# GpSimd constant setup ahead of the bag-index split, in the embedding-bag and MLP kernel

A Trainium2 kernel in raw Bass, reviewed for correctness before it was run.

## The reference

~~~python
import numpy as np
import jax
import jax.numpy as jnp
def _softmax(x, axis=-1):
    return jax.nn.softmax(x, axis=axis)
def _gelu(x):
    return jax.nn.gelu(x, approximate=True)
def _silu(x):
    return jax.nn.silu(x)
def _sigmoid(x):
    return jax.nn.sigmoid(x)
def _layernorm(x, axis=-1, eps=1e-05):
    m = jnp.mean(x, axis=axis, keepdims=True)
    v = jnp.var(x, axis=axis, keepdims=True)
    return (x - m) / jnp.sqrt(v + eps)
def _scatter_add(tgt, idx, src, axis=0):
    return tgt.at[idx].add(src)
def _segment_sum(src, seg, n):
    return jax.ops.segment_sum(src, seg, n)
kernel_name = 'mk_rec_standalone_d1_rec_r8_f362c4'
def setup_inputs(seed: int=0):
    np.random.seed(seed)
    _w = jnp.asarray
    def _rec_inputs():
        import jax
        import jax.numpy as jnp
        _rk = jax.random.key(seed)
        r_dense_features = -0.000520686 + 1.00062 * jax.random.normal(jax.random.fold_in(_rk, 1), (512, 512), jnp.float32)
        r_sparse_features = jax.random.randint(jax.random.fold_in(_rk, 2), (26, 512, 50), 0, 12500, jnp.int32)
        return (r_dense_features, r_sparse_features)
    r_dense_features, r_sparse_features = _rec_inputs()
    def _L0_rec_setup():
        import jax, jax.numpy as jnp
        import numpy as np
        NUM_TABLES = 26
        NUM_EMB = 12500
        EMB_DIM = 64
        DENSE_DIM = 512
        BATCH = 512
        BAG = 50
        HIDDEN_OUT = 512
        def _mlp(x, w1, b1, w2, b2):
            h = jax.nn.relu(x @ w1.T + b1)
            return jax.nn.relu(h @ w2.T + b2)
        key = jax.random.key(seed)
        ks = jax.random.split(key, 12)
        dense_features = jax.random.normal(ks[0], (BATCH, DENSE_DIM), dtype=jnp.float32)
        sparse_features = jax.random.randint(ks[1], (NUM_TABLES, BATCH, BAG), 0, NUM_EMB, dtype=jnp.int64)
        emb_tables = jax.random.normal(ks[2], (NUM_TABLES, NUM_EMB, EMB_DIM), dtype=jnp.float32) * 0.01
        d_w1 = jax.random.normal(ks[3], (DENSE_DIM, DENSE_DIM), dtype=jnp.float32) * (1.0 / np.sqrt(DENSE_DIM))
        d_b1 = jnp.zeros((DENSE_DIM,), dtype=jnp.float32)
        d_w2 = jax.random.normal(ks[4], (EMB_DIM, DENSE_DIM), dtype=jnp.float32) * (1.0 / np.sqrt(DENSE_DIM))
        d_b2 = jnp.zeros((EMB_DIM,), dtype=jnp.float32)
        feat_dim = EMB_DIM * NUM_TABLES + EMB_DIM
        o_w1 = jax.random.normal(ks[5], (HIDDEN_OUT, feat_dim), dtype=jnp.float32) * (1.0 / np.sqrt(feat_dim))
        o_b1 = jnp.zeros((HIDDEN_OUT,), dtype=jnp.float32)
        o_w2 = jax.random.normal(ks[6], (1, HIDDEN_OUT), dtype=jnp.float32) * (1.0 / np.sqrt(HIDDEN_OUT))
        o_b2 = jnp.zeros((1,), dtype=jnp.float32)
        return dict(dense_features=dense_features, sparse_features=sparse_features, emb_tables=emb_tables, d_w1=d_w1, d_b1=d_b1, d_w2=d_w2, d_b2=d_b2, o_w1=o_w1, o_b1=o_b1, o_w2=o_w2, o_b2=o_b2)
    _L0_rec_all = _L0_rec_setup()
    _L0_rec_in = {k: v for k, v in _L0_rec_all.items() if k in ('emb_tables', 'd_w1', 'd_b1', 'd_w2', 'd_b2', 'o_w1', 'o_b1', 'o_w2', 'o_b2')}
    del _L0_rec_all
    return {'r_dense_features': r_dense_features, 'r_sparse_features': r_sparse_features, 'L0_rec_emb_tables': _L0_rec_in['emb_tables'], 'L0_rec_d_w1': _L0_rec_in['d_w1'], 'L0_rec_d_b1': _L0_rec_in['d_b1'], 'L0_rec_d_w2': _L0_rec_in['d_w2'], 'L0_rec_d_b2': _L0_rec_in['d_b2'], 'L0_rec_o_w1': _L0_rec_in['o_w1'], 'L0_rec_o_b1': _L0_rec_in['o_b1'], 'L0_rec_o_w2': _L0_rec_in['o_w2'], 'L0_rec_o_b2': _L0_rec_in['o_b2']}
def reference(r_dense_features, r_sparse_features, L0_rec_emb_tables, L0_rec_d_w1, L0_rec_d_b1, L0_rec_d_w2, L0_rec_d_b2, L0_rec_o_w1, L0_rec_o_b1, L0_rec_o_w2, L0_rec_o_b2):
    import jax
    import jax.numpy as jnp
    def _L0_rec_ref(dense_features, sparse_features, emb_tables, d_w1, d_b1, d_w2, d_b2, o_w1, o_b1, o_w2, o_b2):
        import jax, jax.numpy as jnp
        import numpy as np
        NUM_TABLES = 26
        NUM_EMB = 12500
        EMB_DIM = 64
        DENSE_DIM = 512
        BATCH = 512
        BAG = 50
        HIDDEN_OUT = 512
        def _mlp(x, w1, b1, w2, b2):
            h = jax.nn.relu(x @ w1.T + b1)
            return jax.nn.relu(h @ w2.T + b2)
        dense_x = _mlp(dense_features, d_w1, d_b1, d_w2, d_b2)
        pooled = jax.vmap(lambda tbl, idx: jnp.take(tbl, idx, axis=0).sum(axis=1))(emb_tables, sparse_features)
        B = dense_features.shape[0]
        emb_x = jnp.transpose(pooled, (1, 0, 2)).reshape(B, -1)
        features = jnp.concatenate([dense_x, emb_x], axis=1)
        logits = _mlp(features, o_w1, o_b1, o_w2, o_b2)
        return logits
    y = _L0_rec_ref(r_dense_features, r_sparse_features, L0_rec_emb_tables, L0_rec_d_w1, L0_rec_d_b1, L0_rec_d_w2, L0_rec_d_b2, L0_rec_o_w1, L0_rec_o_b1, L0_rec_o_w2, L0_rec_o_b2)
    return y
_drawn_inputs = setup_inputs
def setup_inputs(seed=0):
    import zlib
    import numpy as np
    out = dict(_drawn_inputs(seed))
    spreads = {'L0_rec_d_b1': (0.0, 0.1), 'L0_rec_d_b2': (0.0, 0.1), 'L0_rec_o_b1': (0.0, 0.1)}
    factors = {}
    for name, (base, spread) in spreads.items():
        noise = np.random.default_rng([zlib.crc32(name.encode()), seed]).standard_normal(out[name].shape)
        drawn = base * np.exp(spread * noise) if base else spread * noise
        out[name] = jnp.asarray(drawn.astype(out[name].dtype))
    for name, factor in factors.items():
        out[name] = (out[name] * factor).astype(out[name].dtype)
    return out
~~~

## The kernel before

This version failed with a data race:

~~~text
RaceCondition: Single-core race (core 0)
READ(inverse_rows) without proper synchronization with prior op WRITE(inverse_rows) which is Pool instruction #9, but this READ is only synchronized with Pool instructions through #7.
Prior Instruction I-133 :  PL Memset out=[dt.float32@inverse_rows_set:[[1, 128], [1, 1]]] mode=Const constant=1009200901 
Current Instruction I-137 :  PL TensorTensor wait:S[index_loaded0]>=16 out=[dt.float32@quotient_set:[[256, 128], [1, 256]]] in=[dt.float32@bag_index0_set:[[256, 128], [1, 256]], dt.float32@inverse_rows_set:[[1, 128], [0, 256]]] op=AluOpType.mult 
~~~

~~~python
from contextlib import ExitStack
import concourse.bass as bass
from concourse import mybir
def embedding_bag_mlp_program(nc, dense_T, bag_index, tables, d_w1T, d_b1, d_w2T, d_b2,
                              o_w1T, o_b1, o_w2T, o_b2, logits):
    fp32, bf16 = mybir.dt.float32, mybir.dt.bfloat16
    ALU = mybir.AluOpType
    ACT = mybir.ActivationFunctionType
    AX = mybir.AxisListType
    P = 128
    T, V, E = tables.shape
    DD, B = dense_T.shape
    HID = o_w1T.shape[1]
    BAG = 50
    ROWS = -(-V // P)
    LAST = V - (P - 1) * ROWS
    HALF = P // 2
    SLOT = P
    NSLOT = B // SLOT
    PAIRS = SLOT // 2
    GROUP = 512 // ROWS
    CHUNK = 2 * GROUP
    GROUPS = [(q, min(GROUP, PAIRS - q)) for q in range(0, PAIRS, GROUP)]
    CHUNKS = [(q, min(CHUNK, PAIRS - q)) for q in range(0, PAIRS, CHUNK)]
    NC, NG = len(CHUNKS), len(GROUPS)
    AHEAD = 2
    PIECES = 7
    PW = ROWS // PIECES * E
    PIECE_AT = {(1, 1): 0, (1, 4): 1, (2, 0): 2, (2, 3): 3, (2, 5): 4, (3, 1): 5, (3, 4): 6}
    MAGIC = 1.5 * 2.0 ** 23
    KD, KH, KF = DD // P, HID // P, T * E // P
    assert ROWS % PIECES == 0 and T % 2 == 0 and NSLOT % 2 == 0 and NSLOT * NC % 2 == 0
    assert NSLOT * NG % 2 == 0 and BAG <= HALF
    ctx = ExitStack()
    with ctx:
        def sb(name, shape, dt):
            return ctx.enter_context(nc.sbuf_tensor(name, shape, dt))
        def pb(name, shape, dt=fp32):
            return ctx.enter_context(nc.psum_tensor(name, shape, dt))
        def sem(name):
            return ctx.enter_context(nc.semaphore(name))
        tab = [sb(f"table{i}", [P, ROWS * E], fp32) for i in range(2)]
        res = [sb(f"residual{i}", [P, ROWS * E], fp32) for i in range(2)]
        counts = [sb(f"counts{i}", [P, SLOT * ROWS], bf16) for i in range(2)]
        oh_hi = [sb(f"onehot_hi{i}", [P, CHUNK, P], bf16) for i in range(2)]
        oh_lo = [sb(f"onehot_lo{i}", [P, CHUNK, ROWS], bf16) for i in range(2)]
        pooled = sb("pooled", [P, NSLOT * T * E], fp32)
        idx = [sb(f"bag_index{i}", [P, B // 2], fp32) for i in range(2)]
        hi2 = [sb(f"hi_twice{i}", [P, B // 2, 2], bf16) for i in range(2)]
        lo2 = [sb(f"lo_twice{i}", [P, B // 2, 2], bf16) for i in range(2)]
        quot, hi_f = (sb(n, [P, B // 2], fp32) for n in ("quotient", "hi_float"))
        inv_rows = sb("inverse_rows", [P, 1], fp32)
        ramp = sb("ramp", [P, P], bf16)
        ident = sb("ident", [P, P], fp32)
        part_sum = sb("part_sum", [P, E], fp32)
        dense_x = sb("dense_x", [E, B], fp32)
        b_d1 = sb("bias_d1", [P, KH], fp32)
        b_d2 = sb("bias_d2", [E, 1], fp32)
        b_o1 = sb("bias_o1", [P, KH], fp32)
        b_o2 = sb("bias_o2", [1, 1], fp32)
        w_o2 = sb("weight_o2", [P, KH], fp32)
        out_row = hi_f[0:1, :], quot[0:1, :]
        parts = [x[:, :].bitcast(bf16) for x in tab]
        parts_h = [x.rearrange("p (w h) -> p w h", h=2) for x in parts]
        res_h = [x[:, :].bitcast(bf16).rearrange("p (w h) -> p w h", h=2) for x in res]
        pooled_s = pooled[:, :].rearrange("p (s f) -> p s f", s=NSLOT)
        xT = res[1][:, 0:KD * B].rearrange("p (k n) -> p k n", k=KD)
        w_d1 = res[1][:, KD * B:KD * (B + HID)].rearrange("p (k n) -> p k n", k=KD)
        w_d2 = res[1][:, KD * (B + HID):KD * (B + HID) + KH * E].rearrange("p (k n) -> p k n", k=KH)
        h_d = pooled[:, 0:KH * B].rearrange("p (k n) -> p k n", k=KH)
        KW = (ROWS * E) // HID
        w_a = tab[0][:, 0:KW * HID].rearrange("p (k n) -> p k n", k=KW)
        w_b = res[0][:, 0:(KF - KW) * HID].rearrange("p (k n) -> p k n", k=KF - KW)
        w_dense = res[0][0:E, (KF - KW) * HID:(KF - KW + 1) * HID]
        h_o = res[1][:, 0:KH * B].rearrange("p (k n) -> p k n", k=KH)
        KC = (KF + 1) // 2
        feat = [counts[k // KC][:, :].bitcast(fp32)[:, (k % KC) * B:(k % KC + 1) * B] for k in range(KF)]
        w_feat = [w_a[:, k, :] if k < KW else w_b[:, k - KW, :] for k in range(KF)]
        ps_cnt = [pb(f"ps_counts{i}", [P, 2, 512]) for i in range(2)]
        ps_acc = [pb(f"ps_pooled{i}", [P, 512]) for i in range(2)]
        ps_mlp = [pb(f"ps_mlp{i}", [P, 512]) for i in range(2)]
        constants = sem("constants")
        tails_zero = sem("tails_zero")
        table_loaded = [sem(f"table_loaded{i}") for i in range(2)]
        index_loaded = [sem(f"index_loaded{i}") for i in range(2)]
        index_split = sem("index_split")
        onehot_ready = sem("onehot_ready")
        group_ready = sem("group_ready")
        counts_ready = sem("counts_ready")
        residual_ready = sem("residual_ready")
        parts_ready = sem("parts_ready")
        slot_done = sem("slot_done")
        reduced = sem("reduced")
        acc_free = sem("acc_free")
        dense_loaded = sem("dense_loaded")
        weights_loaded = sem("weights_loaded")
        mlp_ready = sem("mlp_ready")
        mlp_used = sem("mlp_used")
        feat_ready = sem("feat_ready")
        feat_used = [sem(f"feat_used{i}") for i in range(2)]
        out_stored = sem("out_stored")
        GT, CT = NSLOT * NG, NSLOT * NC
        LOADS = 3 * 16
        LOOPS = T // 2 - 1
        def groups_before(s, c):
            return s * NG + min(2 * c, NG)
        block = ctx.enter_context(nc.Block())
        @block.sync
        def _(sp):
            def load_table(t, i):
                for p0, p1 in ((0, 112), (112, P - 1)):
                    sp.dma_start(tab[i][p0:p1, :],
                                 tables[t, p0 * ROWS:p1 * ROWS, :].rearrange("(p r) e -> p (r e)", r=ROWS)
                                 ).then_inc(table_loaded[i], 16)
                sp.dma_start(tab[i][P - 1:P, 0:LAST * E],
                             tables[t, (P - 1) * ROWS:V, :].rearrange("(p r) e -> p (r e)", p=1)
                             ).then_inc(table_loaded[i], 16)
            sp.wait_ge(tails_zero, 2)
            load_table(0, 0)
            with nc.allow_non_contiguous_dma(reason="bias columns, once"):
                for dst, src in ((xT, dense_T.rearrange("(k p) n -> p k n", p=P)),
                                 (w_d1, d_w1T.rearrange("(k p) n -> p k n", p=P)),
                                 (w_d2, d_w2T.rearrange("(k p) n -> p k n", p=P)),
                                 (b_d1[:, :], d_b1.rearrange("(k p) -> p k", p=P)),
                                 (b_d2[:, :], d_b2.rearrange("(p n) -> p n", n=1)),
                                 (b_o1[:, :], o_b1.rearrange("(k p) -> p k", p=P)),
                                 (b_o2[:, :], o_b2.rearrange("(p n) -> p n", n=1)),
                                 (w_o2[:, :], o_w2T.rearrange("(k p) n -> p (k n)", p=P))):
                    sp.dma_start(dst, src).then_inc(dense_loaded, 16)
            def during(t, i):
                sp.wait_ge(slot_done, t * NSLOT)
                load_table(t + 1, 1 - i)
            with sp.Fori(0, LOOPS) as u:
                during(u * 2, 0)
                during(u * 2 + 1, 1)
            sp.wait_ge(slot_done, (T - 2) * NSLOT)
            load_table(T - 1, 1)
            sp.wait_ge(slot_done, (T - 1) * NSLOT)
            for dst, src in ((w_a, o_w1T[E:E + KW * P, :].rearrange("(k p) n -> p k n", p=P)),
                             (w_b, o_w1T[E + KW * P:, :].rearrange("(k p) n -> p k n", p=P)),
                             (w_dense, o_w1T[0:E, :])):
                sp.dma_start(dst, src).then_inc(weights_loaded, 16)
            sp.wait_ge(mlp_used, 2 * KH + 3)
            for h in range(2):
                sp.dma_start(logits[h * (B // 2):(h + 1) * (B // 2), :].rearrange("b n -> n b"), out_row[h]
                             ).then_inc(out_stored, 16)
            sp.wait_ge(out_stored, 32)
        @block.gpsimd
        def _(pool):
            nc.gpsimd.iota(ramp[:, :], pattern=[[1, P]], base=0, channel_multiplier=0,
                           allow_small_or_imprecise_dtypes=True).then_inc(constants, 1)
            nc.gpsimd.memset(ident[:, :], 0.0).then_inc(constants, 1)
            pool.wait_ge(constants, 2)
            nc.gpsimd.affine_select(out=ident[:, :], in_=ident[:, :], compare_op=ALU.not_equal, fill=1.0,
                                    base=0, pattern=[[-1, P]], channel_multiplier=1).then_inc(constants, 1)
            nc.gpsimd.memset(inv_rows[:, :], 1.0 / ROWS)
            def load_index(t, i):
                pool.dma_start(idx[i][:, :], bag_index[t, :, :]).then_inc(index_loaded[i], 16)
            def split_index(t, i, turn, load):
                two = [P, B // 2, 2]
                pool.wait_ge(index_loaded[i], turn * 16 + 16)
                nc.gpsimd.tensor_tensor(quot[:, :], idx[i][:, :], inv_rows[:, :].broadcast_to([P, B // 2]), ALU.mult)
                pool.drain()
                nc.gpsimd.tensor_scalar(hi_f[:, :], quot[:, :], -(ROWS - 1) / (2.0 * ROWS), None, ALU.add)
                pool.drain()
                nc.gpsimd.tensor_scalar(quot[:, :], hi_f[:, :], MAGIC, None, ALU.add)
                pool.drain()
                nc.gpsimd.tensor_scalar(hi_f[:, :], quot[:, :], -MAGIC, None, ALU.add)
                pool.drain()
                nc.gpsimd.tensor_scalar(quot[:, :], hi_f[:, :], -float(ROWS), None, ALU.mult)
                pool.drain()
                if not (isinstance(t, int) and t < 2):
                    pool.wait_ge(onehot_ready, t * CT - CT)
                nc.gpsimd.tensor_tensor(lo2[i][:, :, :], idx[i][:, :].unsqueeze(2).broadcast_to(two),
                                        quot[:, :].unsqueeze(2).broadcast_to(two), ALU.add
                                        ).then_inc(index_split, 1)
                nc.gpsimd.tensor_copy(hi2[i][:, :, :], hi_f[:, :].unsqueeze(2).broadcast_to(two)
                                      ).then_inc(index_split, 1)
                pool.drain()
                if load:
                    load_index(t + 2, i)
            load_index(0, 0)
            load_index(1, 1)
            split_index(0, 0, 0, True)
            split_index(1, 1, 0, True)
            with pool.Fori(1, LOOPS) as u:
                split_index(u * 2, 0, u, True)
                split_index(u * 2 + 1, 1, u, True)
            split_index(T - 2, 0, LOOPS, False)
            split_index(T - 1, 1, LOOPS, False)
        @block.vector
        def _(dve):
            def onehots(t, i, n):
                k, c = divmod(n, NC)
                q0, m = CHUNKS[c]
                if n == 0:
                    dve.wait_ge(index_split, t * 2 + 2)
                if n >= 2 or not isinstance(t, int) or t >= 1:
                    dve.wait_ge(group_ready, t * GT + groups_before(*divmod(n - 1, NC)))
                col = k * PAIRS + q0
                for dst, src, w in ((oh_hi[n % 2], hi2[i], P), (oh_lo[n % 2], lo2[i], ROWS)):
                    shape = [P, m, w // 2, 2]
                    last = nc.vector.tensor_tensor(
                        dst[:, 0:m, :].rearrange("p m (w two) -> p m w two", two=2),
                        src[:, col:col + m, :].unsqueeze(2).broadcast_to(shape),
                        ramp[:, 0:w].rearrange("p (w two) -> p w two", two=2).unsqueeze(1).broadcast_to(shape),
                        ALU.is_equal)
                last.then_inc(onehot_ready, 1)
            def residual(t, i, x, turn):
                if x == 0:
                    dve.wait_ge(table_loaded[i], turn * LOADS + LOADS)
                w = slice(x * PW, (x + 1) * PW)
                nc.vector.tensor_tensor(res[i][:, w], tab[i][:, w], parts_h[i][:, w, 1], ALU.subtract
                                        ).then_inc(residual_ready, 1)
            def last_part(t, i, x):
                w = slice(x * PW, (x + 1) * PW)
                dve.wait_ge(residual_ready, t * PIECES + x + 1)
                nc.vector.tensor_tensor(parts_h[i][:, w, 0], res[i][:, w], res_h[i][:, w, 1], ALU.subtract
                                        ).then_inc(parts_ready, 1)
            def pool_slot(t, k):
                s = t * NSLOT + k
                acc = ps_acc[k % 2]
                dve.wait_ge(slot_done, s + 1)
                nc.vector.tensor_reduce(part_sum[:, :], acc[:, 0:2 * E].rearrange("p (e h) -> p e h", h=2),
                                        AX.X, ALU.add).then_inc(reduced, 1)
                dve.wait_ge(reduced, s + 1)
                nc.vector.tensor_tensor(pooled_s[:, k, bass.ds(t * E, E)], part_sum[:, :], acc[:, 2 * E:3 * E],
                                        ALU.add).then_inc(acc_free, 1)
            def table(t, i, turn_next, last):
                for k in range(NSLOT):
                    for p in range(NC):
                        n = (k + 1) * NC + AHEAD + p
                        x = None if last else PIECE_AT.get((k, p))
                        if x is not None:
                            residual(t + 1, 1 - i, x, turn_next)
                        if n < CT:
                            onehots(t, i, n)
                        elif not last:
                            onehots(t + 1, 1 - i, n - CT)
                        if x is not None:
                            last_part(t + 1, 1 - i, x)
                    pool_slot(t, k)
            nc.vector.memset(part_sum[:, :], 0.0).then_inc(acc_free, 2)
            for i in range(2):
                nc.vector.memset(tab[i][96:P, LAST * E:], 0.0).then_inc(tails_zero, 1)
            dve.wait_ge(constants, 1)
            for n in range(NC + AHEAD):
                onehots(0, 0, n)
                if n >= AHEAD:
                    residual(0, 0, n - AHEAD, 0)
                    last_part(0, 0, n - AHEAD)
            dve.wait_ge(mlp_used, KH + 1)
            with dve.Fori(0, LOOPS) as u:
                table(u * 2, 0, u, False)
                table(u * 2 + 1, 1, u + 1, False)
            table(T - 2, 0, LOOPS, False)
            table(T - 1, 1, None, True)
            for k in range(1, KF, 2):
                dve.wait_ge(feat_ready, k + 1)
                nc.vector.tensor_copy(feat[k], ps_mlp[1][:, :]).then_inc(feat_used[1], 1)
        @block.scalar
        def _(act):
            def copy_counts(t, n):
                k, g = divmod(n, NG)
                q0, m = GROUPS[g]
                out = counts[k % 2][:, :].rearrange("p (h x) -> p h x", h=2)
                act.wait_ge(group_ready, t * GT + n + 1)
                nc.scalar.activation(out[:, :, q0 * ROWS:(q0 + m) * ROWS], ps_cnt[n % 2][:, :, 0:m * ROWS],
                                     ACT.Copy).then_inc(counts_ready, 1)
            def relu(dst, ps, bias, n):
                act.wait_ge(mlp_ready, n)
                nc.scalar.activation(dst, ps, ACT.Relu, bias=bias).then_inc(mlp_used, 1)
            def table(t, last):
                for n in range(NG, GT):
                    copy_counts(t, n)
                if not last:
                    for n in range(NG):
                        copy_counts(t + 1, n)
            for n in range(NG):
                copy_counts(0, n)
            act.wait_ge(dense_loaded, 8 * 16)
            for m in range(KH):
                relu(h_d[:, m, :], ps_mlp[m % 2][:, :], b_d1[:, m:m + 1], m + 1)
            relu(dense_x[:, :], ps_mlp[KH % 2][0:E, :], b_d2[:, :], KH + 1)
            with act.Fori(0, LOOPS) as u:
                table(u * 2, False)
                table(u * 2 + 1, False)
            table(T - 2, False)
            table(T - 1, True)
            for k in range(0, KF, 2):
                act.wait_ge(feat_ready, k + 1)
                nc.scalar.activation(feat[k], ps_mlp[0][:, :], ACT.Copy).then_inc(feat_used[0], 1)
            for m in range(KH):
                relu(h_o[:, m, :], ps_mlp[m % 2][:, :], b_o1[:, m:m + 1], KH + 1 + m + 1)
            for h in range(2):
                relu(out_row[h], ps_mlp[KH % 2][0:1, h * (B // 2):(h + 1) * (B // 2)], b_o2[:, :], 2 * KH + 2)
        @block.tensor
        def _(pe):
            def count_group(t, n):
                k, g = divmod(n, NG)
                q0, m = GROUPS[g]
                c = g // 2
                ch = k * NC + c
                pe.wait_ge(onehot_ready, t * CT + ch + 1)
                if n >= 2 or not isinstance(t, int) or t >= 1:
                    pe.wait_ge(counts_ready, t * GT + n - 1)
                for q in range(m):
                    for h in range(2):
                        j = slice(h * HALF, h * HALF + BAG)
                        x = q0 + q - CHUNKS[c][0]
                        last = nc.tensor.matmul(ps_cnt[n % 2][:, h, q * ROWS:(q + 1) * ROWS],
                                                oh_hi[ch % 2][j, x, :], oh_lo[ch % 2][j, x, :],
                                                start=True, stop=True)
                last.then_inc(group_ready, 1)
            def accumulate(t, i, k, l0, l1):
                acc = ps_acc[k % 2]
                cnt = counts[k % 2][:, :].rearrange("p (b l) -> p b l", l=ROWS)
                if l0 == 0:
                    if k == 0:
                        pe.wait_ge(parts_ready, t * PIECES + PIECES)
                    pe.wait_ge(counts_ready, t * GT + (k + 1) * NG)
                    pe.wait_ge(acc_free, t * NSLOT + k + 1)
                for l in range(l0, l1):
                    e = slice(l * E, (l + 1) * E)
                    nc.tensor.matmul(acc[:, 0:2 * E], cnt[:, :, l], parts[i][:, 2 * l * E:2 * (l + 1) * E],
                                     start=(l == 0), stop=(l == ROWS - 1), skip_group_check=True)
                    last = nc.tensor.matmul(acc[:, 2 * E:3 * E], cnt[:, :, l], res_h[i][:, e, 1],
                                            start=False, stop=(l == ROWS - 1), skip_group_check=True)
                if l1 == ROWS:
                    last.then_inc(slot_done, 1)
            def table(t, i, last):
                for k in range(NSLOT):
                    for g in range(NG):
                        n = (k + 1) * NG + g
                        if n < GT:
                            count_group(t, n)
                        elif not last:
                            count_group(t + 1, n - GT)
                        accumulate(t, i, k, g * ROWS // NG, (g + 1) * ROWS // NG)
            def layer(ps, lhs, rhs, n):
                if n >= 3:
                    pe.wait_ge(mlp_used, n - 2)
                for k, (a, b) in enumerate(zip(lhs, rhs)):
                    last = nc.tensor.matmul(ps, a, b, start=(k == 0), stop=(k == len(lhs) - 1))
                last.then_inc(mlp_ready, 1)
            for n in range(NG):
                count_group(0, n)
            pe.wait_ge(dense_loaded, 8 * 16)
            for m in range(KH):
                layer(ps_mlp[m % 2][:, :], [w_d1[:, k, m * P:(m + 1) * P] for k in range(KD)],
                      [xT[:, k, :] for k in range(KD)], m + 1)
            pe.wait_ge(mlp_used, KH)
            layer(ps_mlp[KH % 2][0:E, :], [w_d2[:, k, :] for k in range(KH)],
                  [h_d[:, k, :] for k in range(KH)], KH + 1)
            with pe.Fori(0, LOOPS) as u:
                table(u * 2, 0, False)
                table(u * 2 + 1, 1, False)
            table(T - 2, 0, False)
            table(T - 1, 1, True)
            pe.wait_ge(acc_free, T * NSLOT + 2)
            pe.wait_ge(constants, 3)
            pe.wait_ge(mlp_used, KH + 1)
            for k in range(KF):
                if k >= 2:
                    pe.wait_ge(feat_used[k % 2], k // 2)
                for s in range(NSLOT):
                    last = nc.tensor.transpose(ps_mlp[k % 2][:, s * P:(s + 1) * P],
                                               pooled_s[:, s, k * P:(k + 1) * P], ident[:, :])
                last.then_inc(feat_ready, 1)
            pe.wait_ge(weights_loaded, 3 * 16)
            pe.wait_ge(feat_used[0], (KF + 1) // 2)
            pe.wait_ge(feat_used[1], KF // 2)
            for m in range(KH):
                c = slice(m * P, (m + 1) * P)
                layer(ps_mlp[m % 2][:, :], [w_dense[:, c]] + [w[:, c] for w in w_feat],
                      [dense_x[:, :]] + feat, KH + 1 + m + 1)
            pe.wait_ge(mlp_used, 2 * KH + 1)
            layer(ps_mlp[KH % 2][0:1, :], [w_o2[:, k:k + 1] for k in range(KH)],
                  [h_o[:, k, :] for k in range(KH)], 2 * KH + 2)
def kernel(r_dense_features, r_sparse_features, L0_rec_emb_tables, L0_rec_d_w1, L0_rec_d_b1, L0_rec_d_w2,
           L0_rec_d_b2, L0_rec_o_w1, L0_rec_o_b1, L0_rec_o_w2, L0_rec_o_b2):
    import concourse.bacc as bacc
    import numpy as np
    from concourse.bass_utils import run_bass_kernel_spmd
    a = np.asarray
    sparse = a(r_sparse_features)
    tables, batch, bag = sparse.shape
    by_pair = sparse.reshape(tables, batch // 128, 2, 64, bag).transpose(0, 2, 4, 1, 3)
    by_pair = np.pad(by_pair, ((0, 0), (0, 0), (0, 64 - bag), (0, 0), (0, 0)))
    arrays = {
        "dense_T": a(r_dense_features).T,
        "bag_index": by_pair.reshape(tables, 128, batch // 2),
        "tables": a(L0_rec_emb_tables),
        "d_w1T": a(L0_rec_d_w1).T,
        "d_b1": a(L0_rec_d_b1),
        "d_w2T": a(L0_rec_d_w2).T,
        "d_b2": a(L0_rec_d_b2),
        "o_w1T": a(L0_rec_o_w1).T,
        "o_b1": a(L0_rec_o_b1),
        "o_w2T": a(L0_rec_o_w2).T,
        "o_b2": a(L0_rec_o_b2),
    }
    arrays = {n: np.ascontiguousarray(x) for n, x in arrays.items()}
    nc = bacc.Bacc("TRN2", target_bir_lowering=False, num_devices=1)
    args = [nc.dram_tensor(n, x.shape, mybir.dt.from_np(x.dtype), kind="ExternalInput").ap()
            for n, x in arrays.items()]
    out = nc.dram_tensor("logits", (batch, 1), mybir.dt.float32, kind="ExternalOutput").ap()
    embedding_bag_mlp_program(nc, *args, out)
    r = run_bass_kernel_spmd(nc, [arrays], core_ids=[0])
    return r.results[0]["logits"]
~~~

## The change

The kernel pools 26 embedding tables by building per-bag count matrices from one-hot matmuls, multiplying them with a three-way bf16 split of each table, and feeding the pooled features to an MLP. GpSimd splits every index into a row group and a remainder by multiplying with a per-partition reciprocal held in `inv_rows`. The change drains the Pool engine once after the setup constants, so that the reciprocal has landed before the first multiply reads it.

~~~diff
--- before.py
+++ after.py
@@ -153,8 +153,9 @@
             pool.wait_ge(constants, 2)
             nc.gpsimd.affine_select(out=ident[:, :], in_=ident[:, :], compare_op=ALU.not_equal, fill=1.0,
                                     base=0, pattern=[[-1, P]], channel_multiplier=1).then_inc(constants, 1)
             nc.gpsimd.memset(inv_rows[:, :], 1.0 / ROWS)
+            pool.drain()
             def load_index(t, i):
                 pool.dma_start(idx[i][:, :], bag_index[t, :, :]).then_inc(index_loaded[i], 16)
             def split_index(t, i, turn, load):
                 two = [P, B // 2, 2]
~~~

## The check

The check is the build for the chip, then a run in the instruction-level simulator with its race detector on. The run must end, and the outputs must be finite and agree with the reference within bounds. The ways it can end:

A. it passes
B. a data race: two accesses to the same memory (SBUF, PSUM or DRAM) that nothing orders, a PSUM bank conflict among them
C. a semaphore race: a wait that different increments can meet, or an increment or clear that is not ordered with a wait and can change what the wait sees
D. deadlock or hang: instructions wait on each other for ever, whether the build finds the cycle, the simulator stops, or the run times out
E. NaN or inf turns up in an output or on the way
F. wrong values: finite, but they differ from the reference by more than the check allows
G. a read of memory that was never written or still holds another tile's data, or an access out of bounds
H. the build refuses the kernel: no space, an operand or instruction that the hardware rules do not allow, or a check of the builder such as low-precision accumulation
I. the chip stops the program with an error

## The review, before the run

Sizes: ROWS=98, LAST=54, NSLOT=4, 13 groups and 7 chunks per slot, GT=52, CT=28, LOOPS=12.

**The reported race.** `nc.gpsimd.memset(inv_rows[:, :], 1.0 / ROWS)` carries no increment, and the first `tensor_tensor` waited only on `index_loaded`. `pool.drain()` now sits between the two. `inv_rows` is never written again, so one drain covers all 26 uses. `split_index` already relies on the same drain for its `quot`/`hi_f` chain.

**Pool.**
- The last drain in `split_index` precedes `load_index(t + 2, i)` and the next write of `quot`.
- `index_loaded[i]` receives 13 loads, 208 in all. The last wait is 12·16+16 = 208.
- Overwriting `lo2`/`hi2` waits for `onehot_ready` ≥ (t−1)·28, which is the end of table t−2.

**One-hots.** Chunk n reuses the buffer of chunk n−2 and waits for `groups_before` of chunk n−1. For n=0 the value is t·52−1, and for n=1 it is t·52. Both are right, because the final chunk of a slot holds one group. 28 and 52 are even, so buffer parity carries across tables.

**Counts.**
- PE waits for `counts_ready` ≥ t·52+n−1 before it reuses `ps_cnt`.
- ACT overwrites `counts[k%2]` after `group_ready` from a group that PE issues after every accumulate of slot k−2.

**Tables.**
- `load_table(t+1)` waits for `slot_done` ≥ 4t, so table t−1 is finished with that buffer.
- Each wait on `table_loaded` is for all three DMAs (48 per turn).
- `residual` to `last_part` is ordered by `residual_ready`. Parts total 182, matching 25·7+7.
- The zeroed tail of partition 127 stays zero, since the low half recomputes to 0 and the high half is only read.

**PSUM.** 4+2+2 banks are used. In `ps_acc` only the first matmul has `start`. It clears the whole bank's bits, so the third-part columns are overwritten at l=0 and accumulate afterwards, as the Trainium skill's PSUM page describes. `acc_free` begins at 2, and PE waits for s+1.

**MLP and aliases.**
- `h_d` in `pooled` and `xT`/`w_d1` in `res[1]` are protected by DVE's wait for `mlp_used` ≥ 5.
- `w_a`, `w_b` and `w_dense` load after `slot_done` ≥ 100, when table 24 has left `tab[0]` and `res[0]`.
- `feat` in `counts` follows `feat_ready`. `feat_used` ends at 7 and 6, as waited for.
- `mlp_used` ends at 11, which SP waits for. `out_row` reuses `hi_f`/`quot` long after Pool's last read, ordered through `index_split`, DVE, PE and `mlp_ready`.

**Progress.** DVE runs two chunks ahead. Before `pool_slot(t,k)` it has issued every chunk PE needs for slot k+1, so PE can finish slot k. The prelude needs 13 groups, and PE and ACT supply 13. No cycle was found.

**Numerics.** After the offset, the value is h+(l−48.5)/98, at most 0.4949 from h. The margin to a tie is about 0.005, far above fp32 error near 128. Each step stores to an fp32 tile, so the MAGIC rounding holds. Counts (≤50), hi (≤127) and lo (≤97) are exact in bf16, and the three table parts keep about 24 bits.

**Uninitialised reads.** Padded index rows are zero-filled, and the matmuls read only 50 of each 64 partitions. The short last chunk and group are read only to their written length.

**Least trusted place.** `part_sum` in `pool_slot`. The add reads it, and the next `tensor_reduce` overwrites it with no direct wait. In most slots PE's wait on a later one-hot, followed by `slot_done`, closes this. Before the very last slot no one-hots remain. `acc_free` ≥ 104 proves only pools 0 to 101, so pool 102's read and pool 103's write are ordered by the DVE queue alone. That is write-after-read on an in-order engine, whereas the reported race was read-after-write. It is likely physically safe, and fails only if the detector also demands a semaphore there.

A 0.76, B 0.12, C 0.02, D 0.03, E 0.01, F 0.03, G 0.01, H 0.01, I 0.01

Forecast: A

## The result

The version failed with a data race.

~~~text
RaceCondition: Single-core race (core 0)
WRITE(part_sum) without proper synchronization with prior op READ(part_sum) which is DVE instruction #2029, but this WRITE is only synchronized with DVE instructions through #2028.
Prior Instruction I-1001 : DVE TensorTensor wait:S[reduced]>=103 out=[dt.float32@pooled_set+4928:[[6656, 128], [1, 64]]] in=[dt.float32@part_sum_set:[[64, 128], [1, 64]], dt.float32@ps_pooled0_set+128:[[512, 128], [1, 64]]] op=AluOpType.add  update:S[acc_free]++1
Current Instruction I-1003 : DVE TensorReduce wait:S[slot_done]>=104 out=[dt.float32@part_sum_set:[[64, 128], [1, 64]]] in=[dt.float32@ps_pooled1_set:[[512, 128], [2, 64], [1, 2]]] op=AluOpType.add axis=AxisListType.X  update:S[reduced]++1
~~~

## The repair

A later version passed the same check. Against the failing version:

~~~diff
--- before.py
+++ after.py
@@ -52,7 +52,7 @@
         inv_rows = sb("inverse_rows", [P, 1], fp32)
         ramp = sb("ramp", [P, P], bf16)
         ident = sb("ident", [P, P], fp32)
-        part_sum = sb("part_sum", [P, E], fp32)
+        part_sum = [sb(f"part_sum{i}", [P, E], fp32) for i in range(2)]
         dense_x = sb("dense_x", [E, B], fp32)
         b_d1 = sb("bias_d1", [P, KH], fp32)
         b_d2 = sb("bias_d2", [E, 1], fp32)
@@ -222,10 +222,10 @@
                 s = t * NSLOT + k
                 acc = ps_acc[k % 2]
                 dve.wait_ge(slot_done, s + 1)
-                nc.vector.tensor_reduce(part_sum[:, :], acc[:, 0:2 * E].rearrange("p (e h) -> p e h", h=2),
+                nc.vector.tensor_reduce(part_sum[k % 2][:, :], acc[:, 0:2 * E].rearrange("p (e h) -> p e h", h=2),
                                         AX.X, ALU.add).then_inc(reduced, 1)
                 dve.wait_ge(reduced, s + 1)
-                nc.vector.tensor_tensor(pooled_s[:, k, bass.ds(t * E, E)], part_sum[:, :], acc[:, 2 * E:3 * E],
+                nc.vector.tensor_tensor(pooled_s[:, k, bass.ds(t * E, E)], part_sum[k % 2][:, :], acc[:, 2 * E:3 * E],
                                         ALU.add).then_inc(acc_free, 1)
             def table(t, i, turn_next, last):
                 for k in range(NSLOT):
@@ -241,7 +241,7 @@
                         if x is not None:
                             last_part(t + 1, 1 - i, x)
                     pool_slot(t, k)
-            nc.vector.memset(part_sum[:, :], 0.0).then_inc(acc_free, 2)
+            nc.vector.memset(part_sum[0][:, :], 0.0).then_inc(acc_free, 2)
             for i in range(2):
                 nc.vector.memset(tab[i][96:P, LAST * E:], 0.0).then_inc(tails_zero, 1)
             dve.wait_ge(constants, 1)
~~~

## Which parts matter

Each of these was run through the same check:

- only the part of the repair at lines 225 to 228 (from `nc.vector.tensor_reduce(part_sum[:, :], acc[:, 0:2 * E].rearrange("p (`) of the failing version: was refused by the build ("IndexError: too many indices for AP: access pattern is 1-dimensional, but 2 were indexed /   line 192, in embedding_bag_mlp_program: @block.vector /   line 255, in _: table(u * 2, 0, u, False)")
- only the part of the repair at lines 244 to 244 (from `nc.vector.memset(part_sum[:, :], 0.0).then_inc(acc_free, 2)`) of the failing version: was refused by the build ("IndexError: too many indices for AP: access pattern is 1-dimensional, but 2 were indexed /   line 409, in kernel: embedding_bag_mlp_program(nc, *args, out) /   line 192, in embedding_bag_mlp_program: @block.vector")
- the repair without its part at lines 55 to 55 (from `part_sum = sb("part_sum", [P, E], fp32)`) of the failing version: was refused by the build ("IndexError: too many indices for AP: access pattern is 1-dimensional, but 2 were indexed /   line 409, in kernel: embedding_bag_mlp_program(nc, *args, out) /   line 192, in embedding_bag_mlp_program: @block.vector")

## Why

The fault is in code the change did not touch. `pool_slot` uses one scratch tile, `part_sum`, for every slot. The `tensor_reduce` writes it, and the `tensor_tensor` reads it and increments `acc_free`. The next call's `tensor_reduce` overwrites it after `dve.wait_ge(slot_done, s + 1)` only. Nothing on DVE waits for the earlier add.

The message places the pair. `S[reduced]>=103` means s = 102, which is table 25, slot 2. The output offset agrees: 2·26·64 + 25·64 = 4928. `S[slot_done]>=104` is s = 103, table 25, slot 3. The WRITE is synchronized through DVE #2028. That is most plainly the reduce of s = 102, known complete through the wait on `reduced`, with the add next as #2029.

The wait on `slot_done` can only carry what PE itself had waited for. For slot 3 of table 25, PE waits for `acc_free` ≥ 25·4+3+1 = 104. The memset gave 2, so 104 proves 102 adds, s = 0 to 101. The add of s = 102 is the one left out.

Earlier slots are covered by accident. In `table`, PE interleaves `count_group` for the next slot with `accumulate` of this one. `count_group` waits on `onehot_ready` for chunks that DVE issues after the previous `pool_slot`. In table 25, chunks 16 to 22 follow pool 0 and chunks 23 to 27 follow pool 1. After pool 2 none remain, since `CT` is 28 and `last` is true. PE's slot 3 also has no `count_group`, because n starts at 4·13 = 52 = `GT`. So this one pair, out of all slots, has no path.

The added `pool.drain()` did its own job: the `inverse_rows` report is gone, and the run then stopped on this race.

The repair gives `part_sum` two tiles chosen by `k % 2`. The reduce of s = 103 now writes `part_sum[1]`. The last reader of that tile is the add of s = 101, which `acc_free` ≥ 104 proves complete before PE starts slot 3 and so before `slot_done` reaches 104. The scratch now has the same reuse distance as `ps_acc[k % 2]`, whose wait already exists. This is a real ordering for every slot, not a silenced check. It no longer depends on one-hots happening to follow.

The working lines are the two-tile allocation and the `k % 2` choices in `pool_slot`. The memset line only follows the new name and keeps the `acc_free` credit of 2. Its zeros are never needed, because each reduce writes the tile before the add reads it.

The runs of parts do not rank these lines. All three keep `part_sum` a single tensor while indexing it as a list, and failed in the build with "too many indices for AP". They show only that the other edits need the two-tile allocation.

A smaller candidate is `dve.wait_ge(acc_free, s + 2)` before the reduce, keeping one tile. At s = 103 it asks for 105, which includes the add of s = 102. This was not run.

## On a chip

Probably only the checker objects, though nothing shown measures a write after a read on one engine; the Trainium skill's TensorE page gives VectorE a strict first-in-first-out queue, and its VectorE page measures staleness for read-after-write only. The code also leaves a wide gap in time: after `slot_done` reaches 103, DVE has only pool 102's two small instructions to run, while PE must issue 196 matmuls for slot 3, about 4.9 µs at the 25 ns issue floor of the skill's TensorE page. That is a margin and not an ordering.

## The review in hindsight

The review found the exact pair. It named `part_sum` as the least trusted place, saw that "Before the very last slot no one-hots remain", and counted that "`acc_free` ≥ 104 proves only pools 0 to 101". The message names that same pair. The review still chose A and gave B 0.12.

The step that went wrong is the weight put on "That is write-after-read on an in-order engine, whereas the reported race was read-after-write". That sentence is true, and so is the condition that it "fails only if the detector also demands a semaphore there". The review then took it as likely, without evidence, that the detector credits queue order for a write after a read.

The earlier message already spoke against that. Writer and reader were both Pool instructions on one queue, and the detector said the READ was "only synchronized with Pool instructions through #7". It counted what had been proven complete, not what came earlier in the queue. That message did not settle write-after-read, but it made the exemption the thing needing evidence.

The code pointed the same way. `split_index` puts a `pool.drain()` between a read of `quot` and its next overwrite, as well as between writes and reads. An open pair found by counting should then have outweighed the physical argument.

The review's account of the drain on `inv_rows` held up.

## What to carry to other kernels

For a scratch tile reused on one engine, find the wait or the explicit drain that proves the last reader complete before the next writer; this detector refused queue order here for a write after a read on DVE, as it had for a read after a write on Pool. Where the order comes through another engine's waits, recount it at the last trip, since the work that carried it may have run out. When such a tile is given the buffer count and index of a resource whose semaphore already guards reuse, check that the increment follows the tile's last reader and that the next writer is ordered after the wait. After a repaired race, check the rest of the kernel afresh, because the earlier stop can hide a later one.
